# A change to a kernel

A Trainium2 kernel in raw Bass. Each change is traced through the code before it is run; then its result is given, and at the end why.

## The inputs

The reference program's inputs, by name, type and shape:

~~~text
r_user_dense: float32 [2048, 25]
r_user_id: int32 [2048]
r_item_id: int32 [2048]
r_item_category: int32 [2048]
r_item_dur_bkt: int32 [2048]
r_item_dense: float32 [2048, 3]
r_history_seq: int32 [2048, 200]
L0_rec_user_W: float32 [25000, 64]
L0_rec_item_W: float32 [62500, 64]
L0_rec_cat_W: float32 [1000, 16]
L0_rec_dur_W: float32 [20, 8]
L0_rec_hist_W: float32 [62501, 64]
L0_rec_aW0: float32 [256, 64]
L0_rec_ab0: float32 [64]
L0_rec_aW1: float32 [64, 32]
L0_rec_ab1: float32 [32]
L0_rec_aW2: float32 [32, 1]
L0_rec_ab2: float32 [1]
L0_rec_mW0: float32 [244, 256]
L0_rec_mb0: float32 [256]
L0_rec_mW1: float32 [256, 128]
L0_rec_mb1: float32 [128]
L0_rec_mW2: float32 [128, 1]
L0_rec_mb2: float32 [1]
~~~

## The kernel

This version passes the check below. Parts that the changes do not touch are left out, as marked.

~~~python
from contextlib import ExitStack
import concourse.bass as bass
from concourse import mybir
F32 = mybir.dt.float32
I32 = mybir.dt.int32
ALU = mybir.AluOpType
ACT = mybir.ActivationFunctionType
AX = mybir.AxisListType
P = 128
SLOTS = 8
PAIRS = SLOTS // 2
MASKED = -1.0e9
ABSENT = -3.0e9
MIN_CHUNKS = 2
PAD_KEY = 0.25
def build(nc, a, out):
    B, L = a["history"].shape
    LAST = a["hist_W"].shape[0] - 1
    D = a["hist_W"].shape[1]
    G = B // P
    MAXC = L // SLOTS
    T = G * MAXC + 2
    LAST_KEY = -(LAST + 1.0)
    DUMMY = 4
    NK = (G * MAXC + MAXC) * SLOTS
    NU, NI = a["user_W"].shape[0], a["item_W"].shape[0]
    NC_, DC = a["cat_W"].shape
    ND, DD = a["dur_W"].shape
    H1, H2 = a["aW1"].shape
    FU, FI = a["user_dense"].shape[1], a["item_dense"].shape[1]
    M0, M1 = a["mW1"].shape
    X_USER, X_ITEM, X_UD = 0, D, 2 * D
    M_CAT, M_UD = 2 * D, 2 * D + DC + DD
    X_ID = X_UD + FU
    X_POOL = X_ID + FI
    XW = X_POOL + D
    XB = XW - P
    NV = -(-NC_ // P)
    KC = NC_ // NV
    CD = 32
    BF16 = mybir.dt.bfloat16
    N = PAIRS * P
    AW = D + 1
# ... lines 44 to 46 left out
    with ctx:
        def sb(name, shape, dt=F32):
            return ctx.enter_context(nc.sbuf_tensor(name, shape, dt))
        def psum(name, shape):
            return ctx.enter_context(nc.psum_tensor(name, shape, F32))
        def sem(name):
            return ctx.enter_context(nc.semaphore(name))
# ... lines 54 to 67 left out
        gathers_to = sb("gathers_to", [1, T], I32)
# ... lines 69 to 78 left out
        picked = sb("picked", [P, 4, G, G])
        dense_nat = sb("dense_nat", [P, G, FU + FI])
        dense_pick = sb("dense_pick", [P, FU + FI, G])
        probs_pick = sb("probs_pick", [P, G, G])
        probs_nat = sb("probs_nat", [P, G])
        wrap_ids = sb("wrap_ids", [P, 4, G])
        scratch = sb("scratch", [P, G * L])
        in_range = scratch[:, :].rearrange("p (g l) -> p g l", g=G)
        wide = scratch[:, 0:4 * N].rearrange("p (r k n) -> p r k n", r=2, k=2)
        row_count = sb("row_count", [P, G])
        max_col = sb("max_col", [G, 1])
        chunks_i = sb("chunks_i", [G, 1], I32)
        chunks_i2 = sb("chunks_i2", [G, 1], I32)
        chunks_f = sb("chunks_f", [G, 1])
        plan = sb("plan", [1, 64], I32)
        ident = sb("ident", [P, P])
        scan = sb("scan", [G, 2 * G + 1])
        key = sb("key", [P, L])
# ... lines 97 to 125 left out
        x_pe = sb("x_pe", [P, XW])
        xT = sb("xT", [P, 2 * P])
# ... lines 128 to 148 left out
        hl2 = sb("hl2", [H2, 2, N])
        vocab = sb("vocab", [P, NV + 1])
        tab = sb("tab", [P, NV + 1, CD])
        tab_parts = sb("tab_parts", [P, NV + 1, 3 * CD], BF16)
        tab_part = sb("tab_part", [P, NV + 1, CD])
        tab_rest = sb("tab_rest", [P, NV + 1, CD])
        hot = sb("hot", [P, NV + 1, N], BF16)
        cd_T = sb("cd_T", [3 * CD, (G + 1) * P])
        mw_cd = sb("mw_cd", [3 * CD, M0])
        mw0 = sb("mw0", [P, 2, M0])
        mw1 = sb("mw1", [P, 2, M1])
        mw2 = sb("mw2", [P, 1])
        mb0 = sb("mb0", [P, 2])
        mb1 = sb("mb1", [P, 1])
        mb2 = sb("mb2", [P, 1])
        psT = psum("psT", [P, 512])
        psL1 = psum("psL1", [P, 512])
        psL2 = psum("psL2", [P, 512])
        psS = psum("psS", [P, 512])
        psX = psum("psX", [P, 512])
        psM0 = psum("psM0", [P, 512])
# ... lines 170 to 173 left out
        slots_ready = sem("slots_ready")
# ... lines 175 to 178 left out
        hist0_gathered = sem("hist0_gathered")
# ... lines 180 to 184 left out
        pool_zeroed = sem("pool_zeroed")
# ... lines 186 to 198 left out
        last_l3 = sem("last_l3")
        tables_loaded = sem("tables_loaded")
        mlp_loaded = sem("mlp_loaded")
        ids_wide = sem("ids_wide")
        wide_kept = sem("wide_kept")
        hot_ready = sem("hot_ready")
        cd_summed = sem("cd_summed")
        cd_kept = sem("cd_kept")
        dense_step = sem("dense_step")
        plan_ready = sem("plan_ready")
        w_ready = sem("w_ready")
        sorted_ = sem("sorted_")
        sorting = sem("sorting")
        sort_chain = sem("sort_chain")
        prep_step = sem("prep_step")
# ... lines 214 to 234 left out
        xT_done = sem("xT_done")
        xT_ready = sem("xT_ready")
# ... lines 237 to 244 left out
        def grouped(ap):
            return ap.rearrange("(p g) f -> p g f", g=G)
        def load_chunks(eng, g):
            return eng.value_load(plan[0:1, bass.ds(g, 1)], min_val=MIN_CHUNKS, max_val=MAXC)
        def load_before(eng, g):
            return eng.value_load(plan[0:1, bass.ds(g + 32, 1)], min_val=0, max_val=G * MAXC)
        turned = (psT, psX, psM0, psM1)
        last_ps = (psL1, psY)
        block = ctx.enter_context(nc.Block())
        N_CONST, N_WEIGHT, N_DENSE, N_TABLE, N_MLP = 4, 22, 2, 3, 12
        @block.sync
        def _(sp):
            for k in range(4):
                part = slice(k * (G // 4), (k + 1) * (G // 4))
                sp.dma_start(hist_nat[:, part, :], grouped(a["history"])[:, part, :]).then_inc(hist_loaded[k], 16)
            sp.dma_start(lanes[:, :], a["lanes"]).then_inc(consts_loaded, 16)
            sp.dma_start(ident[:, :], a["ident"]).then_inc(consts_loaded, 16)
            sp.dma_start(scan[:, :], a["scan"]).then_inc(consts_loaded, 16)
            sp.dma_start(starts[:, :], a["starts"]).then_inc(consts_loaded, 16)
            sp.dma_start(vocab[:, :], a["vocab"]).then_inc(tables_loaded, 16)
            sp.dma_start(dense_nat[:, :, 0:FU], grouped(a["user_dense"])).then_inc(dense_loaded, 16)
            sp.dma_start(dense_nat[:, :, FU:FU + FI], grouped(a["item_dense"])).then_inc(dense_loaded, 16)
            sp.wait_ge(slots_ready, 2)
            total = sp.value_load(plan[0:1, 32 + G:33 + G], min_val=G * MIN_CHUNKS, max_val=G * MAXC)
            halves = sp.snap((total + 1) // 2)
            for p in range(2):
                sp.wait_ge(sorted_, p + 1)
                sp.dma_start(idx[p][:, :], rows_all[:, p * SLOTS:(p + 1) * SLOTS]).then_inc(idx_loaded[p], 16)
            with sp.Fori(0, halves) as i:
                for p in range(2):
                    count = sp.value_load(gathers_to[0:1, bass.ds(i * 2 + p, 1)], min_val=1, max_val=T * SLOTS)
                    sp.wait_ge(gathered[p], count * 16)
                    sp.sem_inc(landed, 1)
                    sp.wait_ge(sorted_, i * 2 + (3 + p))
                    sp.dma_start(idx[p][:, :], rows_all[:, bass.ds(i * (2 * SLOTS) + (2 + p) * SLOTS, SLOTS)]
                                 ).then_inc(idx_loaded[p], 16)
            sp.sem_inc(landed, 1)
            last = sp.snap(halves * 16 + 16)
            for p in range(2):
                sp.wait_ge(idx_loaded[p], last)
            sp.wait_ge(probs_ready, 2)
            sp.dma_start(out.rearrange("(p g) -> p g", g=G), probs_nat[:, :]).then_inc(stored, 16)
            sp.wait_ge(stored, 16)
        @block.gpsimd
        def _(pool):
            def rows(table, ids, dst):
                return pool.indirect_dma_start(
                    out=dst, out_offset=None, in_=table, in_offset=bass.IndirectOffsetOnAxis(ap=ids, axis=0))
            def slot_row(p, j):
                rows(a["hist_W"], idx[p][:, j:j + 1], hist_in[:, p, j, :]).then_inc(gathered[p], 16)
            pool.memset(vals_all[:, :], LAST_KEY)
            pool.memset(rows_x[:, :, :, :], 1.0)
            pool.memset(hist_in[:, :, :, :], 0.0)
            pool.memset(hist_ids[:, G, :], LAST).then_inc(pool_zeroed, 1)
            pool.wait_ge(pool_zeroed, 1)
            pool.wait_ge(ranks_ready, 1)
            EARLY = 4
            def history(g):
                rows(a["history"], hist_row[:, g:g + 1], hist_ids[:, g, :]
                     ).then_inc(hist_gathered if g else hist0_gathered, 16)
            for g in range(EARLY):
                history(g)
            pool.wait_ge(ids_ready, 1)
            for g in range(G):
                rows(a["item_W"], row_ids[:, 1, g:g + 1], x_all[:, g + 1, X_ITEM:X_ITEM + D]).then_inc(emb_gathered, 16)
            for g in range(EARLY, G):
                history(g)
            for g in range(G):
                rows(a["user_W"], row_ids[:, 0, g:g + 1], x_all[:, g + 1, X_USER:X_USER + D]).then_inc(side_gathered, 16)
            pool.wait_ge(plan_ready, 1)
            pool.wait_ge(zeroed, 1)
            pool.wait_ge(slots_ready, 2)
            total = pool.value_load(plan[0:1, 32 + G:33 + G], min_val=G * MIN_CHUNKS, max_val=G * MAXC)
            with pool.Fori(0, pool.snap((total + 1) // 2)) as i:
# ... lines 319 to 332 left out
        def _(act):
# ... lines 334 to 339 left out
            def load(dst, src):
                act.dma_start(dst, src).then_inc(weights_loaded, 16)
                return 1
# ... lines 343 to 360 left out
            act.dma_start(tab[0:KC, 0:NV, 0:DC], a["cat_W"].rearrange("(k p) f -> p k f", p=KC)
                          ).then_inc(tables_loaded, 16)
            act.dma_start(tab[0:ND, NV, DC:DC + DD], a["dur_W"]).then_inc(tables_loaded, 16)
            mlp_loads = [(mw_cd[k * CD:k * CD + DC + DD, :], a["mW0"][M_CAT:M_UD, :]) for k in range(3)]
            mlp_loads += [(mw0[:, 0, :], a["mW0"][0:P, :]), (mw0[0:XB, 1, :], a["mW0"][M_UD:M_UD + XB, :])]
# ... lines 366 to 372 left out
            assert len(mlp_loads) == N_MLP
            act.sem_inc(copied, 4)
            act.wait_ge(weights_loaded, 16 * n)
            act.wait_ge(setup_pe, 3)
            act.activation(bias_last[:, :], psM0[0:D, 0:1], ACT.Identity, bias=b0[0:D, :]).then_inc(bias_read, 1)
            def keep_wide(r):
                act.wait_ge(ids_wide, r + 1)
                if r >= 2:
                    act.wait_ge(hot_ready, r - 1)
                act.activation(wide[:, r % 2, 0, :], psL1[:, :], ACT.Copy)
                act.activation(wide[:, r % 2, 1, :], psL2[:, :], ACT.Copy).then_inc(wide_kept, 1)
            def keep_cd(r):
                act.wait_ge(cd_summed, r + 1)
                act.activation(cd_T[:, P + r * N:P + (r + 1) * N], psM0[0:3 * CD, :], ACT.Copy).then_inc(cd_kept, 1)
            keep_wide(0)
            keep_wide(1)
            keep_cd(0)
            for r in range(G // 4):
                act.wait_ge(item_turned, r + 1)
                act.activation(itemT[0:D, r * N:(r + 1) * N], turned[r][0:D, :], ACT.Copy).then_inc(item_kept, 1)
            for k in range(G // 4 + 1):
                if k < G // 4:
                    act.wait_ge(last_l1, k + 1)
# ... lines 396 to 399 left out
                if k >= 1:
                    act.wait_ge(last_l2, k)
                    if k >= 3:
                        act.wait_ge(last_l3, k - 2)
                    act.activation(hl2[:, (k - 1) % 2, :], psL2[0:H2, :], ACT.Relu, bias=b1[0:H2, :]
                                   ).then_inc(last_h2, 1)
            keep_cd(1)
            keep_wide(2)
            keep_wide(3)
            keep_cd(2)
            keep_cd(3)
            act.wait_ge(mlp_loaded, 16 * N_MLP)
            def mlp_parts(slot, g1):
                def rows():
                    act.wait_ge(x_ready, g1)
                    act.wait_ge(dense_step, slot * 2 + 1)
                    act.activation(x_pe[:, :], x_all[:, slot, :] if isinstance(slot, int)
                                   else x_all[:, bass.ds(slot, 1), :].rearrange("p o f -> p (o f)"),
                                   ACT.Copy).then_inc(x_copied, 1)
                def transposed_rows():
                    act.wait_ge(xT_done, g1)
                    act.activation(xT[:, 0:P], psX[:, 0:P], ACT.Copy)
                    act.activation(xT[0:XB, P:2 * P], psX[0:XB, P:2 * P], ACT.Copy).then_inc(xT_ready, 1)
                def layer0():
                    act.wait_ge(m0_done, g1)
                    act.activation(m0[:, 0:P], psM0[:, 0:P], ACT.Relu, bias=mb0[:, 0:1])
                    act.activation(m0[:, P:2 * P], psM0[:, P:2 * P], ACT.Relu, bias=mb0[:, 1:2]
                                   ).then_inc(m0_ready, 1)
                def layer1():
                    act.wait_ge(m1_done, g1)
                    act.activation(m1[:, :], psM1[:, 0:P], ACT.Relu, bias=mb1[:, :]).then_inc(m1_ready, 1)
                def logit():
                    act.wait_ge(y_done, g1)
                    dst = logits[:, slot:slot + 1] if isinstance(slot, int) else logits[:, bass.ds(slot, 1)]
                    act.activation(dst, psY[:, 0:1], ACT.Copy).then_inc(y_read, 1)
                return rows, transposed_rows, layer0, layer1, logit
            none = [lambda: None] * 5
            act.sem_inc(weighted, 1)
            act.wait_ge(side_gathered, 16 * G)
            act.wait_ge(pool_zeroed, 1)
            def rows_of(half):
                if isinstance(half, int):
                    return hist_in[:, half, :, :], rows_x[:, half, 0:SLOTS, 0:D]
                return (hist_in[:, bass.ds(half, 1), :, :].rearrange("p o j d -> p (o j) d"),
                        rows_x[:, bass.ds(half, 1), 0:SLOTS, 0:D].rearrange("p o j d -> p (o j) d"))
            def copy_hist(half):
                act.activation(hist_pe[:, :].rearrange("p (j d) -> p j d", d=D), rows_of(half)[0], ACT.Copy
                               ).then_inc(copied, 1)
            def copy_rows(half):
                src, dst = rows_of(half)
                act.activation(dst, src, ACT.Copy).then_inc(copied, 1)
            act.wait_ge(landed, 1)
            copy_hist(0)
            copy_rows(0)
            act.wait_ge(transposed, 1)
            act.activation(hT[:, :], psT[:, :], ACT.Copy).then_inc(hT_ready, 1)
            def chunk(t, mlp=none):
                rows, transposed_rows, layer0, layer1, logit = mlp
# ... lines 458 to 462 left out
                act.wait_ge(l1_done, t + 1)
                act.activation(h1[:, :], psL1[:, :], ACT.Relu, bias=b0[:, :]).then_inc(h1_ready, 1)
                act.wait_ge(pooled, t + 2)
                copy_rows(other)
                transposed_rows()
                act.wait_ge(transposed, t + 2)
                act.activation(hT[:, :], psT[:, :], ACT.Copy).then_inc(hT_ready, 1)
                act.wait_ge(l2_done, t + 1)
                act.activation(h2[:, :], psL2[:, 0:N // 2], ACT.Relu, bias=b1[:, :]).then_inc(h2_ready, 1)
                layer0()
                layer1()
# ... lines 474 to 490 left out
        def _(pe):
            pe.wait_ge(consts_loaded, 16 * N_CONST)
            pe.wait_ge(counts_ready, 1)
            pe.transpose(psX[0:G, 0:P], rank_count[:, :], ident[:, :]).then_inc(setup_pe, 1)
            pe.wait_ge(chunks_ready, 1)
            pe.matmul(psX[0:1, P:P + 2 * G + 1], chunks_f[:, :], scan[:, :], start=True, stop=True
                      )
            pe.matmul(psX[0:G, 2 * P:2 * P + 1], scan[:, G:2 * G], chunks_f[:, :], start=True, stop=True
                      ).then_inc(setup_pe, 1)
            pe.wait_ge(slots_ready, 1)
            pe.matmul(psM1[0:1, 0:T], ones[:, :], in_group[:, :], start=True, stop=True).then_inc(slots_summed, 1)
            pe.wait_ge(w_ready, 1)
            pe.matmul(psM0[0:D, 0:1], w_hist[0:D, 0:D], last_col[:, :], start=True, stop=True
                      ).then_inc(setup_pe, 1)
            def widen(r):
                if r:
                    pe.wait_ge(wide_kept, r)
                for q in range(4):
                    g = 4 * r + q
                    pe.matmul(psL1[:, q * P:(q + 1) * P], rank_rows[:, 2, g:g + 1].broadcast_to([P, P]), ident[:, :],
                              start=True, stop=True)
                    ins = pe.matmul(psL2[:, q * P:(q + 1) * P], rank_rows[:, 3, g:g + 1].broadcast_to([P, P]),
                                    ident[:, :], start=True, stop=True)
                ins.then_inc(ids_wide, 1)
            def look_up(r):
                pe.wait_ge(hot_ready, r + 1)
                if r:
                    pe.wait_ge(cd_kept, r)
                for k in range(NV + 1):
                    rows = KC if k < NV else ND
                    ins = pe.matmul(psM0[0:3 * CD, :], tab_parts[0:rows, k, :], hot[0:rows, k, :],
                                    start=(k == 0), stop=(k == NV))
                ins.then_inc(cd_summed, 1)
            pe.wait_ge(ids_ready, 1)
            widen(0)
            widen(1)
            look_up(0)
            pe.wait_ge(cd_kept, 1)
            pe.wait_ge(emb_gathered, 16 * G)
            pe.wait_ge(bias_read, 1)
            pe.wait_ge(slots_ready, 2)
            for r in range(G // 4):
                for q in range(4):
                    ins = pe.transpose(turned[r][0:D, q * P:(q + 1) * P], x_all[:, 4 * r + q + 1, X_ITEM:X_ITEM + D],
                                       ident[:, :])
                ins.then_inc(item_turned, 1)
            pe.wait_ge(wide_kept, 2)
            for k in range(G // 4 + 2):
                if k < G // 4:
# ... lines 540 to 542 left out
                    pe.matmul(last_ps[k % 2][0:D, :], w_last[:, :], itemT[0:D, k * N:(k + 1) * N],
                              start=True, stop=True).then_inc(last_l1, 1)
                if 0 <= k - 1 < G // 4:
                    pe.wait_ge(last_h1, k)
                    if k >= 2:
                        pe.wait_ge(last_h2, k - 1)
                    pe.matmul(psL2[0:H2, :], w1[0:D, 0:H2], hl1[:, (k - 1) % 2, :], start=True, stop=True
                              ).then_inc(last_l2, 1)
                if k >= 2:
                    pe.wait_ge(last_h2, k - 1)
                    for q in range(4):
                        b = 16 + 4 * (k - 2) + q
                        ins = pe.matmul(psS[:, b:b + 1], hl2[:, (k - 2) % 2, q * P:(q + 1) * P], w2[0:H2, 0:1],
                                        start=True, stop=True)
                    ins.then_inc(last_l3, 1)
            pe.wait_ge(item_low, G // 4)
            look_up(1)
            widen(2)
            widen(3)
            look_up(2)
            look_up(3)
            pe.wait_ge(mlp_loaded, 16 * N_MLP)
            pe.wait_ge(cd_kept, G // 4)
            def transpose_rows():
                for q in range(PAIRS):
                    ins = pe.transpose(psT[:, q * P:(q + 1) * P], hist_pe[:, q * P:(q + 1) * P], ident[:, :])
                ins.then_inc(transposed, 1)
            def mlp_parts(slot, g1):
                def rows():
                    pe.wait_ge(x_copied, g1)
                    pe.transpose(psX[:, 0:P], x_pe[:, 0:P], ident[:, :])
                    pe.transpose(psX[0:XB, P:2 * P], x_pe[:, P:XW], ident[:, :]).then_inc(xT_done, 1)
                def layer0():
                    pe.wait_ge(xT_ready, g1)
                    for h in range(2):
                        pe.matmul(psM0[:, h * P:(h + 1) * P], mw0[:, 0, h * P:(h + 1) * P], xT[:, 0:P],
                                  start=True, stop=False)
                        pe.matmul(psM0[:, h * P:(h + 1) * P], mw0[0:XB, 1, h * P:(h + 1) * P],
                                  xT[0:XB, P:2 * P], start=False, stop=False)
                        ins = pe.matmul(psM0[:, h * P:(h + 1) * P], mw_cd[:, h * P:(h + 1) * P],
                                        cd_T[:, bass.ds(slot * P, P)], start=False, stop=True)
                    ins.then_inc(m0_done, 1)
                def layer1():
                    pe.wait_ge(m0_ready, g1)
                    for h in range(2):
                        ins = pe.matmul(psM1[:, 0:P], mw1[:, h, :], m0[:, h * P:(h + 1) * P],
                                        start=(h == 0), stop=(h == 1))
                    ins.then_inc(m1_done, 1)
                def logit():
                    pe.wait_ge(m1_ready, g1)
                    pe.matmul(psY[:, 0:1], m1[:, :], mw2[:, :], start=True, stop=True).then_inc(y_done, 1)
                return rows, layer0, layer1, logit
            none = [lambda: None] * 4
            def chunk(t, item, mlp=none):
# ... lines 597 to 601 left out
                pe.wait_ge(pT_ready, t + 1)
                pe.matmul(psL1[:, :], w_prod[:, :], pT[:, :], start=False, stop=True).then_inc(l1_done, 1)
                rows()
                pe.wait_ge(copied, t * 2 + 7)
                transpose_rows()
                pe.wait_ge(h1_ready, t + 1)
                for u in range(2):
                    ins = pe.matmul(psL2[u * 2 * H2:(u + 1) * 2 * H2, 0:2 * P], w1[:, :],
                                    h1[:, u * 2 * P:(u + 1) * 2 * P], start=True, stop=True)
                ins.then_inc(l2_done, 1)
                layer0()
                pe.wait_ge(h2_ready, t + 1)
                pe.wait_ge(scores_read, t + 1)
                for q in range(2):
                    dst = psS[:, 0:SLOTS].rearrange("p (u q e) -> p u q e", u=2, q=2)[:, :, q, :]
                    ins = pe.matmul(dst, h2[:, q * P:(q + 1) * P],
                                    w2[:, :].rearrange("p (u e) -> p u e", u=2), start=True, stop=True)
                ins.then_inc(scored, 1)
                layer1()
                logit()
# ... lines 622 to 635 left out
        def _(dve):
            step = [0]
            def chain(ins):
                step[0] += 1
                ins.then_inc(setup_dve, 1)
                dve.wait_ge(setup_dve, step[0])
            dve.memset(x_all[:, 0, :], 0.0)
            dve.memset(e9[:, :], 1.0)
            dve.memset(ones[:, :], 1.0)
            dve.memset(neg_max[:, :], 0.0)
            for w in (w_hist, w_diff, w_prod, w1, w2, mw_cd):
                dve.memset(w[:, :], 0.0)
            dve.memset(cd_T[:, 0:P], 0.0)
            dve.memset(tab[:, :, :], 0.0)
            dve.memset(last_row[:, D:AW], 1.0)
            dve.memset(logits[:, :], 0.0)
            dve.memset(plan[:, :], DUMMY)
            dve.memset(last_score[:, G:G + 1], 0.0).then_inc(zeroed, 1)
            dve.wait_ge(zeroed, 1)
            for k in range(4):
                part = slice(k * (G // 4), (k + 1) * (G // 4))
                dve.wait_ge(hist_loaded[k], 16)
                chain(dve.tensor_scalar(in_range[:, part, :], hist_nat[:, part, :], float(LAST), None, ALU.is_lt))
                ins = dve.tensor_reduce(row_count[:, part], in_range[:, part, :], AX.X, ALU.add)
            chain(ins)
            dve.wait_ge(consts_loaded, 16 * N_CONST)
# ... lines 662 to 699 left out
            chain(dve.tensor_copy(plan[:, 0:G], psX[0:1, P:P + G]))
            dve.tensor_copy(plan[:, 32:33 + G], psX[0:1, P + G:P + 2 * G + 1]).then_inc(plan_ready, 1)
            dve.wait_ge(plan_ready, 1)
            chain(dve.tensor_scalar(before_slots[:, :], psX[0:G, 2 * P:2 * P + 1], float(SLOTS), None, ALU.mult))
# ... lines 704 to 706 left out
            chain(dve.tensor_scalar(in_group[:, :], in_group[:, :], 0.0, float(SLOTS), ALU.max, ALU.min))
            dve.tensor_tensor(in_group[:, :], in_group[:, :], in_later[:, :], ALU.add).then_inc(slots_ready, 1)
            dve.wait_ge(slots_summed, 1)
            chain(dve.tensor_scalar(slots_of[:, :], psM1[0:1, 0:T], 1.0, None, ALU.max))
            dve.sem_inc(slots_ready, 1)
            PREP = 8
            def prepare(g, n0):
                ids = hist_ids[:, bass.ds(g, 1), :].rearrange("p o l -> p (o l)")
                dve.wait_ge(prep_step, n0)
                dve.tensor_scalar(key_wrap[:, :], ids, 0.0, float(LAST + 1), ALU.is_lt, ALU.mult
                                  ).then_inc(prep_step, 1)
                dve.wait_ge(prep_step, n0 + 1)
                dve.tensor_tensor(key_row[:, :], ids, key_wrap[:, :], ALU.add).then_inc(prep_step, 1)
                dve.wait_ge(prep_step, n0 + 2)
                dve.tensor_scalar(key_wrap[:, :], key_row[:, :], 0.0, float(LAST), ALU.max, ALU.min
                                  ).then_inc(prep_step, 1)
                dve.wait_ge(prep_step, n0 + 3)
                dve.tensor_scalar(key_row[:, :], key_wrap[:, :], -1.0, -1.0, ALU.mult, ALU.add
                                  ).then_inc(prep_step, 1)
                dve.tensor_scalar(pen_pad[:, :], ids, 0.0, PAD_KEY, ALU.is_equal, ALU.mult
                                  ).then_inc(prep_step, 1)
                dve.wait_ge(prep_step, n0 + 5)
                dve.tensor_tensor(key[:, :], key_row[:, :], pen_pad[:, :], ALU.add).then_inc(prep_step, 1)
                dve.wait_ge(prep_step, n0 + 6)
                dve.tensor_scalar(key_row[:, :], key[:, :], LAST_KEY, None, ALU.is_le).then_inc(prep_step, 1)
                dve.wait_ge(prep_step, n0 + 7)
                dve.tensor_reduce(n_last[:, bass.ds(g, 1)], key_row[:, :], AX.X, ALU.add).then_inc(prep_step, 1)
            def sort_step(k):
                flat = bass.ds(k * SLOTS, SLOTS)
                dve.max(top8[:, :], key[:, :]).then_inc(sort_chain, 1)
                dve.wait_ge(sort_chain, k * 3 + 1)
                dve.tensor_scalar(rows_all[:, flat], top8[:, :], -1.0, -1.0, ALU.mult, ALU.add
                                  ).then_inc(sorted_, 1)
                dve.tensor_scalar(vals_all[:, flat], top8[:, :], 1.0, None, ALU.mult).then_inc(sort_chain, 1)
                dve.match_replace(key[:, :], top8[:, :], key[:, :], LAST_KEY).then_inc(sort_chain, 1)
                dve.wait_ge(sort_chain, k * 3 + 3)
                dve.sem_inc(sorting, 1)
# ... lines 744 to 756 left out
            START = 4
            def start_score(g, n0):
                n = n_last[:, bass.ds(g, 1)]
                dve.tensor_scalar(has_last[:, :], n, 0.0, None, ALU.is_gt).then_inc(prep_step, 1)
                dve.wait_ge(prep_step, n0 + 1)
                dve.tensor_scalar(has_pen[:, :], has_last[:, :], -ABSENT, ABSENT, ALU.mult, ALU.add
                                  ).then_inc(prep_step, 1)
                dve.tensor_tensor(last_kept[:, :], last_score[:, bass.ds(g, 1)], has_last[:, :], ALU.mult
                                  ).then_inc(prep_step, 1)
                dve.wait_ge(prep_step, n0 + 3)
                dve.tensor_tensor(last_start[:, bass.ds(g, 1)], last_kept[:, :], has_pen[:, :], ALU.add
                                  ).then_inc(prep_step, 1)
            dve.wait_ge(weights_loaded, 16 * (N_WEIGHT + 4))
            dve.tensor_tensor(w_hist[:, :], w_hist[:, :], w_diff[:, :], ALU.add)
            dve.tensor_scalar(w_item[D:P, :], w_item[D:P, :], -1.0, None, ALU.mult)
            chain(dve.tensor_tensor(w_tmp[:, :], w_item[0:D, 0:D], w_diff_lo[:, :], ALU.subtract))
            dve.scalar_tensor_tensor(out=w_last[:, :], in0=w_prod[0:D, 0:D], scalar=last_col[:, :],
                                     in1=w_tmp[:, :], op0=ALU.mult, op1=ALU.add).then_inc(w_ready, 1)
            chain(dve.tensor_copy(sums[0][:, :], slots_of[:, :]))
            shift, k = 2, 0
            while shift < T:
                dve.tensor_copy(sums[1 - k][:, 0:shift], sums[k][:, 0:shift])
                chain(dve.tensor_tensor(sums[1 - k][:, shift:T], sums[k][:, shift:T], sums[k][:, 0:T - shift],
                                        ALU.add))
                shift, k = 2 * shift, 1 - k
            dve.tensor_copy(gathers_to[:, :], sums[k][:, :]).then_inc(slots_ready, 1)
            dve.wait_ge(tables_loaded, 16 * N_TABLE)
            rest = tab
            for k in range(3):
                part = tab_parts[:, :, k * CD:(k + 1) * CD]
                chain(dve.tensor_copy(part, rest[:, :, :]))
                if k < 2:
                    chain(dve.tensor_copy(tab_part[:, :, :], part))
                    chain(dve.tensor_tensor(tab_rest[:, :, :], rest[:, :, :], tab_part[:, :, :], ALU.subtract))
                    rest = tab_rest
            def find_ids(r):
                dve.wait_ge(wide_kept, r + 1)
                if r:
                    dve.wait_ge(cd_summed, r)
                for k in range(NV + 1):
                    ins = dve.tensor_scalar(hot[:, k, :], wide[:, r % 2, k // NV, :], vocab[:, k:k + 1], None,
                                            ALU.is_equal)
                ins.then_inc(hot_ready, 1)
            find_ids(0)
            for r in range(G // 4):
                dve.wait_ge(item_kept, r + 1)
                dve.tensor_copy(itemT[D:P, r * N:(r + 1) * N], turned[r][0:D, :]).then_inc(item_low, 1)
            find_ids(1)
            PER_GROUP = PREP + 4 + START
            dve.sem_inc(prep_step, 1)
            FIRST = 1
            dve.wait_ge(pool_zeroed, 1)
            dve.wait_ge(hist0_gathered, 16)
            with dve.Fori(0, 1) as z:
                n_first, k_first = load_chunks(dve, z), load_before(dve, z)
                prepare(z, z + FIRST)
                dve.wait_ge(prep_step, z + (FIRST + PREP))
                dve.sem_inc(sorting, 1)
                with dve.Fori(0, n_first) as c:
                    sort_step(k_first + c)
            dve.wait_ge(last_l3, G // 4)
            chain(dve.tensor_scalar(last_score[:, 0:G], psS[:, 16:16 + G], b2[:, :], None, ALU.add))
            find_ids(2)
            find_ids(3)
            dve.wait_ge(dense_loaded, 16 * N_DENSE)
            dve.sem_inc(scores_read, 1)
            dve.sem_inc(pooled, 1)
            dve.sem_inc(dense_step, 1)
            dve.wait_ge(hist_gathered, 16 * (G - 1))
            def times_item(g, t):
                item = itemT[:, bass.ds(g * P, P)].rearrange("p (o n) -> p o n", o=1).broadcast_to([P, PAIRS, P])
                dve.wait_ge(hT_ready, t + 1)
                dve.tensor_tensor(pT[:, :].rearrange("p (q n) -> p q n", q=PAIRS),
                                  psT[:, :].rearrange("p (q n) -> p q n", q=PAIRS), item, ALU.mult
                                  ).then_inc(pT_ready, 1)
            def sum_before(t, half, other):
                dve.wait_ge(weighted, t + 1)
                dve.wait_ge(copied, t * 2 + 4)
                dve.wait_ge(pooled, t + 1)
                dve.tensor_tensor(prod[:, :, :],
                                  rows_x[:, bass.ds(other, 1), :, :].rearrange("p o j f -> p (o j) f"),
                                  e9[:, :].rearrange("p (j o) -> p j o", o=1).broadcast_to([P, SLOTS + 1, AW]),
                                  ALU.mult).then_inc(soft_step, 1)
                dve.wait_ge(soft_step, t * 3 + 1)
                dve.tensor_reduce(rows_x[:, bass.ds(half, 1), SLOTS, :].rearrange("p o f -> p (o f)"),
                                  prod[:, :, :].rearrange("p j f -> p f j"), AX.X, ALU.add).then_inc(pooled, 1)
            def softmax(t):
                flat = bass.ds(t * SLOTS, SLOTS)
                dve.wait_ge(scored, t + 1)
                dve.scalar_tensor_tensor(out=score9[:, 0:SLOTS], in0=psS[:, 0:SLOTS], scalar=b2[:, :],
                                         in1=keep_all[:, flat], op0=ALU.add, op1=ALU.mult
                                         ).then_inc(scores_read, 1)
                dve.wait_ge(scores_read, t + 2)
                dve.tensor_tensor(score9[:, 0:SLOTS], score9[:, 0:SLOTS], pen_all[:, flat], ALU.add
                                  ).then_inc(soft_step, 1)
                dve.wait_ge(soft_step, t * 3 + 3)
                dve.tensor_reduce(neg_max[:, :], score9[:, :], AX.X, ALU.max, negate=True).then_inc(masked, 1)
            def go_on(g, t, half, other):
                times_item(g, t)
                sum_before(t, half, other)
                dve.tensor_scalar(score9[:, SLOTS:SLOTS + 1], neg_max[:, :], -1.0, None, ALU.mult
                                  ).then_inc(soft_step, 1)
            def pick_dense(g):
                dve.wait_ge(dense_step, g * 2 + 1)
                dve.tensor_tensor(dense_pick[:, :, :], dense_nat[:, :, :].rearrange("p g f -> p f g"),
                                  is_at[:, bass.ds(g, 1), :].broadcast_to([P, FU + FI, G]), ALU.mult
                                  ).then_inc(dense_step, 1)
                dve.wait_ge(dense_step, g * 2 + 2)
                dve.tensor_reduce(x_all[:, bass.ds(g + 1, 1), X_UD:X_POOL].rearrange("p o f -> p (o f)"),
                                  dense_pick[:, :, :], AX.X, ALU.add).then_inc(dense_step, 1)
            def finish(slot, half, t, n0):
                acc = rows_x[:, bass.ds(half, 1), SLOTS, :].rearrange("p o f -> p (o f)")
                dve.wait_ge(pooled, t + 2)
                dve.reciprocal(inv_sum[:, :], acc[:, D:AW]).then_inc(fin_step, 1)
                dve.wait_ge(fin_step, n0 + 1)
                dst = x_all[:, slot, X_POOL:XW] if isinstance(slot, int) else \
                    x_all[:, bass.ds(slot, 1), X_POOL:XW].rearrange("p o f -> p (o f)")
                dve.tensor_scalar(dst, acc[:, 0:D], inv_sum[:, :], None, ALU.mult).then_inc(x_ready, 1)
                return acc
            with dve.Fori(0, G) as g:
                before = load_before(dve, g)
                steps = g * PER_GROUP + (FIRST + PREP)
                times_item(g, before)
                start = dve.compute_val(dve.snap(before % 2))
# ... lines 881 to 884 left out
                dve.wait_ge(x_ready, g + 1)
                dve.tensor_scalar(acc, last_row[:, :], n_last[:, bass.ds(g, 1)], None, ALU.mult).then_inc(fin_step, 1)
                dve.wait_ge(prep_step, steps + 8)
                dve.tensor_scalar(score9[:, SLOTS:SLOTS + 1], last_start[:, bass.ds(g, 1)], 1.0, None, ALU.mult
# ... lines 889 to 894 left out
                pick_dense(g)
                prepare(g + 1, steps + 8)
                next_before = dve.value_load(plan[0:1, bass.ds(g + 33, 1)], min_val=0, max_val=G * MAXC)
                dve.wait_ge(prep_step, steps + 8 + PREP)
                dve.sem_inc(sorting, 1)
                sort_step(next_before + 0)
                softmax(t)
                sort_step(next_before + 1)
                chunks = load_chunks(dve, g)
                next_chunks = dve.value_load(plan[0:1, bass.ds(g + 1, 1)], min_val=MIN_CHUNKS, max_val=MAXC)
                with dve.Fori(2, chunks) as c:
                    t = dve.snap(before + c)
                    half = dve.compute_val(dve.snap(t % 2))
                    go_on(g, t, half, dve.compute_val(dve.snap((t + 1) % 2)))
                    with dve.If(c < next_chunks):
                        sort_step(next_before + c)
                    softmax(t)
                with dve.If(chunks < next_chunks):
                    with dve.Fori(chunks, next_chunks) as c:
                        sort_step(next_before + c)
            with dve.Fori(0, 1) as z:
                total = dve.value_load(plan[0:1, bass.ds(z + (32 + G), 1)], min_val=G * MIN_CHUNKS, max_val=G * MAXC)
# ... lines 917 to 924 left out
_NAMES = {
# ... lines 926 to 931 left out
def kernel(**inputs):
# ... lines 933 to 941 left out
    lanes = np.tile(np.arange(groups + 1, dtype=np.float32), (P, 1))
# ... lines 943 to 945 left out
    rows = arrays["cat_W"].shape[0] // pieces
    vocab = np.arange(P, dtype=np.float32)[:, None] + np.float32(rows) * np.arange(pieces + 1, dtype=np.float32)
# ... lines 948 to 950 left out
    arrays["starts"] = np.tile(np.arange(t, dtype=np.float32) * SLOTS, (groups, 1))
    args = {k: nc.dram_tensor(f"in_{k}", v.shape, mybir.dt.from_np(v.dtype), kind="ExternalInput").ap()
            for k, v in arrays.items()}
    out = nc.dram_tensor("out_y", [arrays["history"].shape[0]], F32, kind="ExternalOutput").ap()
# ... lines 955 to 958 left out
~~~

## The check

Each version is built for the chip and then run in the instruction-level simulator with its race detector on. The run must end, and the outputs must be finite and agree with the reference within bounds. A version can fail by a data race, a semaphore race, a deadlock, NaN or inf, wrong values, a read of memory that it has not written, or a refusal by the build. The simulator fills memory that was never written with NaN and refuses most reads of bytes that still belong to an earlier tile.

## Change 1, to the kernel above

~~~diff
--- before.py
+++ after.py
@@ -82,9 +82,9 @@
         probs_pick = sb("probs_pick", [P, G, G])
         probs_nat = sb("probs_nat", [P, G])
         wrap_ids = sb("wrap_ids", [P, 4, G])
-        scratch = sb("scratch", [P, G * L])
-        in_range = scratch[:, :].rearrange("p (g l) -> p g l", g=G)
-        wide = scratch[:, 0:4 * N].rearrange("p (r k n) -> p r k n", r=2, k=2)
+        scratch = sb("scratch", [P, max(G * L, 2 * G * P)])
+        in_range = scratch[:, 0:G * L].rearrange("p (g l) -> p g l", g=G)
+        wide = scratch[:, 0:2 * G * P].rearrange("p (k b) -> p k b", k=2)
         row_count = sb("row_count", [P, G])
         max_col = sb("max_col", [G, 1])
         chunks_i = sb("chunks_i", [G, 1], I32)
@@ -152,8 +152,8 @@
         tab_parts = sb("tab_parts", [P, NV + 1, 3 * CD], BF16)
         tab_part = sb("tab_part", [P, NV + 1, CD])
         tab_rest = sb("tab_rest", [P, NV + 1, CD])
-        hot = sb("hot", [P, NV + 1, N], BF16)
-        cd_T = sb("cd_T", [3 * CD, (G + 1) * P])
+        hot = sb("hot", [P, NV + 1, P], BF16)
+        cd_T = sb("cd_T", [3 * CD, P])
         mw_cd = sb("mw_cd", [3 * CD, M0])
         mw0 = sb("mw0", [P, 2, M0])
         mw1 = sb("mw1", [P, 2, M1])
@@ -202,8 +202,6 @@
         ids_wide = sem("ids_wide")
         wide_kept = sem("wide_kept")
         hot_ready = sem("hot_ready")
-        cd_summed = sem("cd_summed")
-        cd_kept = sem("cd_kept")
         dense_step = sem("dense_step")
         plan_ready = sem("plan_ready")
         w_ready = sem("w_ready")
@@ -264,7 +262,7 @@
             sp.dma_start(vocab[:, :], a["vocab"]).then_inc(tables_loaded, 16)
             sp.dma_start(dense_nat[:, :, 0:FU], grouped(a["user_dense"])).then_inc(dense_loaded, 16)
             sp.dma_start(dense_nat[:, :, FU:FU + FI], grouped(a["item_dense"])).then_inc(dense_loaded, 16)
-            sp.wait_ge(slots_ready, 2)
+            sp.wait_ge(slots_ready, 3)
             total = sp.value_load(plan[0:1, 32 + G:33 + G], min_val=G * MIN_CHUNKS, max_val=G * MAXC)
             halves = sp.snap((total + 1) // 2)
             for p in range(2):
@@ -377,16 +375,10 @@
             act.activation(bias_last[:, :], psM0[0:D, 0:1], ACT.Identity, bias=b0[0:D, :]).then_inc(bias_read, 1)
             def keep_wide(r):
                 act.wait_ge(ids_wide, r + 1)
-                if r >= 2:
-                    act.wait_ge(hot_ready, r - 1)
-                act.activation(wide[:, r % 2, 0, :], psL1[:, :], ACT.Copy)
-                act.activation(wide[:, r % 2, 1, :], psL2[:, :], ACT.Copy).then_inc(wide_kept, 1)
-            def keep_cd(r):
-                act.wait_ge(cd_summed, r + 1)
-                act.activation(cd_T[:, P + r * N:P + (r + 1) * N], psM0[0:3 * CD, :], ACT.Copy).then_inc(cd_kept, 1)
+                act.activation(wide[:, 0, r * N:(r + 1) * N], psL1[:, :], ACT.Copy)
+                act.activation(wide[:, 1, r * N:(r + 1) * N], psL2[:, :], ACT.Copy).then_inc(wide_kept, 1)
             keep_wide(0)
             keep_wide(1)
-            keep_cd(0)
             for r in range(G // 4):
                 act.wait_ge(item_turned, r + 1)
                 act.activation(itemT[0:D, r * N:(r + 1) * N], turned[r][0:D, :], ACT.Copy).then_inc(item_kept, 1)
@@ -403,11 +395,8 @@
                         act.wait_ge(last_l3, k - 2)
                     act.activation(hl2[:, (k - 1) % 2, :], psL2[0:H2, :], ACT.Relu, bias=b1[0:H2, :]
                                    ).then_inc(last_h2, 1)
-            keep_cd(1)
             keep_wide(2)
             keep_wide(3)
-            keep_cd(2)
-            keep_cd(3)
             act.wait_ge(mlp_loaded, 16 * N_MLP)
             def mlp_parts(slot, g1):
                 def rows():
@@ -419,7 +408,8 @@
                 def transposed_rows():
                     act.wait_ge(xT_done, g1)
                     act.activation(xT[:, 0:P], psX[:, 0:P], ACT.Copy)
-                    act.activation(xT[0:XB, P:2 * P], psX[0:XB, P:2 * P], ACT.Copy).then_inc(xT_ready, 1)
+                    act.activation(xT[0:XB, P:2 * P], psX[0:XB, P:2 * P], ACT.Copy)
+                    act.activation(cd_T[:, :], psX[0:3 * CD, 2 * P:3 * P], ACT.Copy).then_inc(xT_ready, 1)
                 def layer0():
                     act.wait_ge(m0_done, g1)
                     act.activation(m0[:, 0:P], psM0[:, 0:P], ACT.Relu, bias=mb0[:, 0:1])
@@ -512,20 +502,9 @@
                     ins = pe.matmul(psL2[:, q * P:(q + 1) * P], rank_rows[:, 3, g:g + 1].broadcast_to([P, P]),
                                     ident[:, :], start=True, stop=True)
                 ins.then_inc(ids_wide, 1)
-            def look_up(r):
-                pe.wait_ge(hot_ready, r + 1)
-                if r:
-                    pe.wait_ge(cd_kept, r)
-                for k in range(NV + 1):
-                    rows = KC if k < NV else ND
-                    ins = pe.matmul(psM0[0:3 * CD, :], tab_parts[0:rows, k, :], hot[0:rows, k, :],
-                                    start=(k == 0), stop=(k == NV))
-                ins.then_inc(cd_summed, 1)
             pe.wait_ge(ids_ready, 1)
             widen(0)
             widen(1)
-            look_up(0)
-            pe.wait_ge(cd_kept, 1)
             pe.wait_ge(emb_gathered, 16 * G)
             pe.wait_ge(bias_read, 1)
             pe.wait_ge(slots_ready, 2)
@@ -556,13 +535,10 @@
                                         start=True, stop=True)
                     ins.then_inc(last_l3, 1)
             pe.wait_ge(item_low, G // 4)
-            look_up(1)
             widen(2)
             widen(3)
-            look_up(2)
-            look_up(3)
             pe.wait_ge(mlp_loaded, 16 * N_MLP)
-            pe.wait_ge(cd_kept, G // 4)
+            pe.wait_ge(wide_kept, G // 4)
             def transpose_rows():
                 for q in range(PAIRS):
                     ins = pe.transpose(psT[:, q * P:(q + 1) * P], hist_pe[:, q * P:(q + 1) * P], ident[:, :])
@@ -571,7 +547,13 @@
                 def rows():
                     pe.wait_ge(x_copied, g1)
                     pe.transpose(psX[:, 0:P], x_pe[:, 0:P], ident[:, :])
-                    pe.transpose(psX[0:XB, P:2 * P], x_pe[:, P:XW], ident[:, :]).then_inc(xT_done, 1)
+                    pe.transpose(psX[0:XB, P:2 * P], x_pe[:, P:XW], ident[:, :])
+                    pe.wait_ge(hot_ready, slot + 1)
+                    for k in range(NV + 1):
+                        rows = KC if k < NV else ND
+                        ins = pe.matmul(psX[0:3 * CD, 2 * P:3 * P], tab_parts[0:rows, k, :], hot[0:rows, k, :],
+                                        start=(k == 0), stop=(k == NV))
+                    ins.then_inc(xT_done, 1)
                 def layer0():
                     pe.wait_ge(xT_ready, g1)
                     for h in range(2):
@@ -580,7 +562,7 @@
                         pe.matmul(psM0[:, h * P:(h + 1) * P], mw0[0:XB, 1, h * P:(h + 1) * P],
                                   xT[0:XB, P:2 * P], start=False, stop=False)
                         ins = pe.matmul(psM0[:, h * P:(h + 1) * P], mw_cd[:, h * P:(h + 1) * P],
-                                        cd_T[:, bass.ds(slot * P, P)], start=False, stop=True)
+                                        cd_T[:, :], start=False, stop=True)
                     ins.then_inc(m0_done, 1)
                 def layer1():
                     pe.wait_ge(m0_ready, g1)
@@ -645,7 +627,7 @@
             dve.memset(neg_max[:, :], 0.0)
             for w in (w_hist, w_diff, w_prod, w1, w2, mw_cd):
                 dve.memset(w[:, :], 0.0)
-            dve.memset(cd_T[:, 0:P], 0.0)
+            dve.memset(hot[:, :, :], 0.0).then_inc(hot_ready, 1)
             dve.memset(tab[:, :, :], 0.0)
             dve.memset(last_row[:, D:AW], 1.0)
             dve.memset(logits[:, :], 0.0)
@@ -772,6 +754,18 @@
             chain(dve.tensor_tensor(w_tmp[:, :], w_item[0:D, 0:D], w_diff_lo[:, :], ALU.subtract))
             dve.scalar_tensor_tensor(out=w_last[:, :], in0=w_prod[0:D, 0:D], scalar=last_col[:, :],
                                      in1=w_tmp[:, :], op0=ALU.mult, op1=ALU.add).then_inc(w_ready, 1)
+            PER_GROUP = PREP + 4 + START
+            dve.sem_inc(prep_step, 1)
+            FIRST = 1
+            dve.wait_ge(pool_zeroed, 1)
+            dve.wait_ge(hist0_gathered, 16)
+            with dve.Fori(0, 1) as z:
+                n_first, k_first = load_chunks(dve, z), load_before(dve, z)
+                prepare(z, z + FIRST)
+                dve.wait_ge(prep_step, z + (FIRST + PREP))
+                dve.sem_inc(sorting, 1)
+                with dve.Fori(0, n_first) as c:
+                    sort_step(k_first + c)
             chain(dve.tensor_copy(sums[0][:, :], slots_of[:, :]))
             shift, k = 2, 0
             while shift < T:
@@ -789,36 +783,13 @@
                     chain(dve.tensor_copy(tab_part[:, :, :], part))
                     chain(dve.tensor_tensor(tab_rest[:, :, :], rest[:, :, :], tab_part[:, :, :], ALU.subtract))
                     rest = tab_rest
-            def find_ids(r):
-                dve.wait_ge(wide_kept, r + 1)
-                if r:
-                    dve.wait_ge(cd_summed, r)
-                for k in range(NV + 1):
-                    ins = dve.tensor_scalar(hot[:, k, :], wide[:, r % 2, k // NV, :], vocab[:, k:k + 1], None,
-                                            ALU.is_equal)
-                ins.then_inc(hot_ready, 1)
-            find_ids(0)
             for r in range(G // 4):
                 dve.wait_ge(item_kept, r + 1)
                 dve.tensor_copy(itemT[D:P, r * N:(r + 1) * N], turned[r][0:D, :]).then_inc(item_low, 1)
-            find_ids(1)
-            PER_GROUP = PREP + 4 + START
-            dve.sem_inc(prep_step, 1)
-            FIRST = 1
-            dve.wait_ge(pool_zeroed, 1)
-            dve.wait_ge(hist0_gathered, 16)
-            with dve.Fori(0, 1) as z:
-                n_first, k_first = load_chunks(dve, z), load_before(dve, z)
-                prepare(z, z + FIRST)
-                dve.wait_ge(prep_step, z + (FIRST + PREP))
-                dve.sem_inc(sorting, 1)
-                with dve.Fori(0, n_first) as c:
-                    sort_step(k_first + c)
             dve.wait_ge(last_l3, G // 4)
             chain(dve.tensor_scalar(last_score[:, 0:G], psS[:, 16:16 + G], b2[:, :], None, ALU.add))
-            find_ids(2)
-            find_ids(3)
             dve.wait_ge(dense_loaded, 16 * N_DENSE)
+            dve.wait_ge(wide_kept, G // 4)
             dve.sem_inc(scores_read, 1)
             dve.sem_inc(pooled, 1)
             dve.sem_inc(dense_step, 1)
@@ -864,6 +835,12 @@
                 dve.wait_ge(dense_step, g * 2 + 2)
                 dve.tensor_reduce(x_all[:, bass.ds(g + 1, 1), X_UD:X_POOL].rearrange("p o f -> p (o f)"),
                                   dense_pick[:, :, :], AX.X, ALU.add).then_inc(dense_step, 1)
+            def find_ids(g):
+                dve.wait_ge(xT_done, g + 1)
+                for k in range(NV + 1):
+                    ins = dve.tensor_scalar(hot[:, k, :], wide[:, k // NV, bass.ds(g * P, P)], vocab[:, k:k + 1],
+                                            None, ALU.is_equal)
+                ins.then_inc(hot_ready, 1)
             def finish(slot, half, t, n0):
                 acc = rows_x[:, bass.ds(half, 1), SLOTS, :].rearrange("p o f -> p (o f)")
                 dve.wait_ge(pooled, t + 2)
@@ -900,6 +877,7 @@
                 sort_step(next_before + 0)
                 softmax(t)
                 sort_step(next_before + 1)
+                find_ids(g)
                 chunks = load_chunks(dve, g)
                 next_chunks = dve.value_load(plan[0:1, bass.ds(g + 1, 1)], min_val=MIN_CHUNKS, max_val=MAXC)
                 with dve.Fori(2, chunks) as c:
~~~

### Trace

**Step 1. The hunks in order.**
1. `scratch` becomes `max(G*L, 2*G*P)` columns. `in_range` is a slice of it, and `wide` goes from `[P,2,2,N]` to `[P,2,G*P]`.
2. `hot` shrinks to 128 columns per plane, and `cd_T` to `[96,128]`.
3. `cd_summed` and `cd_kept` are removed.
4. SP waits for `slots_ready` 3 instead of 2.
5. ACT: `keep_wide` writes by r without a reuse wait, and `keep_cd` is gone. `transposed_rows` also copies `psX[0:96,256:384]` to `cd_T`.
6. PE: `look_up` is gone. `rows()` waits for `hot_ready` and runs NV+1 matmuls into psX, `layer0` reads `cd_T[:, :]`, and `wide_kept` 4 replaces `cd_kept` 4.
7. DVE: a memset of `hot` increments `hot_ready`. The first sort moves ahead of the prefix sums. `find_ids(g)` goes into the group loop, and a `wide_kept` wait is added.

**Step 2. Sizes.** `turned` has four banks and `keep_wide(3)` is called, so G = 16 and N = 512. `wide` takes 2*16*128 = 4096 floats, 16384 bytes. The old `wide` slice needed 2048 columns inside `G*L`, so G*L >= 2048 and growth is at most 8192 bytes. `cd_T` drops from 17*128*4 = 8704 bytes to 512, which frees 8192, and `hot` frees (NV+1)*768 more. The total does not grow. `in_range` stays G*L wide, so its rearrange is exact.

**Step 3. Can `wide` meet live `in_range` data?** r=0 writes columns 0..511 and 2048..2559; r=3 writes 1536..2047 and 3584..4095. All follow `ids_wide`, which follows `pe.wait_ge(ids_ready, 1)`. The printed reader of `in_range` is the `row_count` reduce, closed by `chain(ins)` before the constants wait. The lines that raise `ids_ready` are left out; the printed users come earlier in setup. Each r has its own columns, so the removed reuse wait on `hot_ready` guards nothing now.

**Step 4. psL1 and psL2.** Does dropping the look-ups expose them? `widen(1)` waits for `wide_kept` 1, and the last-item layers wait for `wide_kept` 2. At k=5 PE waits for `last_h2` 4, the final ACT read of psL2, and `last_h1` 4 was awaited at k=4. Then `widen(2)` waits for `wide_kept` 2 and `widen(3)` for 3. The main chunks follow `pe.wait_ge(wide_kept, G // 4)`. Both banks are free at each new write.

**Step 5. psM0 and the other turned banks.** `look_up(0)` and its `cd_kept` wait no longer precede the item transposes. The remaining earlier psM0 reader is the ACT `bias_last`, and `pe.wait_ge(bias_read, 1)` stays. psX's plan reads end before `slots_ready` 1, and psM1's `slots_of` read is chained before `slots_ready` 2, which PE awaits. After the items, `item_low` 4 covers the DVE reads and, because DVE waited for `item_kept`, the ACT reads too.

**Step 6. The moved first sort.** It needs `hist0_gathered`, `pool_zeroed` and the plan. Pool issues the gather after `ranks_ready`, raised earlier on DVE in lines left out; no printed step makes that wait on a later DVE item. `w_ready` is raised before the sort, so PE and ACT proceed. `setup_dve` numbering is untouched because the sort uses `prep_step` and `sort_chain`. `prep_step` still starts with one `sem_inc` and `prepare(z, z + FIRST)` uses base 1.

**Step 7. `gathers_to`.** Can SP now read it before it is written? Formerly `sorted_` 1 and 2 implied it was complete; now sorting precedes it. The increments are `in_group` (1), `sem_inc` (2) and the copy into `gathers_to` (3). SP waits for 3, so its `value_load` sees written bytes. DVE reaches that copy without anything from SP's later part. The Pool loop is partly left out; its index tables come from SP DMAs issued after that wait. Closed by `sp.wait_ge(slots_ready, 3)`.

**Step 8. `tab_parts` before the first look-up.** `hot_ready` reaches 1 at the setup memset, long before `tab_parts` exists, so slot 0's wait for 1 does not order that read. Another edge is needed. DVE ends every `tab_parts` write with `chain`, which waits for completion, and only afterwards issues the `itemT` copies raising `item_low`. PE runs `pe.wait_ge(item_low, G // 4)` before any `rows()`. The read is ordered, and zero `hot` times finite parts gives zero, matching the old zero block. Every row is initialised through the `tab` memset.

**Step 9. `hot` counts.** The memset gives 1 and `find_ids(g)` gives g+2. Slot s needs s+1: slot 0 uses 1, slot 1 uses 2 (`find_ids(0)`), slot 8 uses 9 (`find_ids(7)`), slot 16 uses 17 (`find_ids(15)`). The ids match: slot g+1 formerly read columns (g+1)*P of a `cd_T` whose group data began at P, now `wide` columns g*P. For reuse, `find_ids(g)` waits for `xT_done` g+1, raised by the last look-up matmul of slot g. The Trainium skill states that MATMULs complete in program order, so all reads of `hot` are over.

**Step 10. Can that wait hang?** The calls passing `slot` to chunks are left out. `finish` and the `x_ready` g+1 wait sit in group g, with MIN_CHUNKS = 2, so slot g belongs to one of the first two chunks. DVE runs `softmax(t)` for the second before `find_ids(g)`, and it waits for `scored`, which PE raises after `rows()`. ACT's copy needs `dense_step` 2g+1, supplied by `pick_dense(g-1)`. PE's `hot_ready` g+1 came from group g-1. No cycle appears.

**Step 11. psX in the loop.** It receives columns 0..127, 128..255 and 256..383, in one 2 KiB bank. The k=0 `start=True` clears has_written for the bank; the transposes do not accumulate later, so their data stays. k=1..NV add on columns 256..383 with nothing in between. ACT reads only after `xT_done`, now on the final matmul. PE's next psX write follows its earlier `xT_ready` wait in `layer0`, and that increment is now on the third ACT copy, so no collision is left.

**Step 12. `cd_T`.** PE reads it after `xT_ready` g1. ACT rewrites it after the next `xT_done`, which PE raises after the previous `layer0` matmuls. All 96x128 elements are written first.

**Step 13. Operands and names.** `hot[:, k, :]` and `wide[:, k // NV, bass.ds(g * P, P)]` are both `[P,128]`, in SBUF, starting at partition 0; dynamic slices with `g * P` already occur on `itemT`. The local `rows` inside `rows()` shadows only the function's own name, and the outer return still gives the function. `wide` is complete for DVE by `dve.wait_ge(wide_kept, G // 4)`, whose PE side needs `item_low`, raised earlier.

**Step 14. Weighing.** No fault stands. The riskiest new access is slot 0's read of `tab_parts`, which `hot_ready` 1 does not protect; `pe.wait_ge(item_low, G // 4)` closes it. Next is the overwrite of `hot`, closed by `dve.wait_ge(xT_done, g + 1)`. Residual doubt lies in the left-out chunk calls and Pool loop. The forecast is a pass.

Verdict before the run: it passes the check (chance of passing: 87 in 100).

### Result

The version passed the check.

## Why change 1 passed

A near version read memory that it had not written, or went out of bounds:

~~~text
RuntimeError: Attempt to read data for sbuf tensor gathers_to (id: 21) accessed memory that's uninitialized
~~~

From that version to this one:

~~~diff
--- before.py
+++ after.py
@@ -263,5 +263,5 @@
             sp.dma_start(dense_nat[:, :, 0:FU], grouped(a["user_dense"])).then_inc(dense_loaded, 16)
             sp.dma_start(dense_nat[:, :, FU:FU + FI], grouped(a["item_dense"])).then_inc(dense_loaded, 16)
-            sp.wait_ge(slots_ready, 2)
+            sp.wait_ge(slots_ready, 3)
             total = sp.value_load(plan[0:1, 32 + G:33 + G], min_val=G * MIN_CHUNKS, max_val=G * MAXC)
             halves = sp.snap((total + 1) // 2)
~~~

The moved first sort is the tender place. Before the change, DVE wrote `gathers_to` and only later ran the first `sort_step` calls, so SP's `sp.wait_ge(sorted_, p + 1)` stood after that write in practice. Now the sort comes before the prefix sums over `sums`. `sorted_` can reach 2 while `gathers_to` is still empty, and SP then runs `sp.value_load(gathers_to[0:1, bass.ds(i * 2 + p, 1)], ...)`.

`slots_ready` has three increments: the `in_group` add, `dve.sem_inc(slots_ready, 1)`, and `dve.tensor_copy(gathers_to[:, :], sums[k][:, :]).then_inc(slots_ready, 1)`. Only the third says that the table exists. `sp.wait_ge(slots_ready, 3)` waits for it. The near version differs only in waiting for 2, and its message names an uninitialized read of `gathers_to`, which is that load.

The rule comes from the code: the awaited count must include the writer's own increment, or a later one that implies the write is complete, as `sorted_` did before the change. The other risks close too: `item_low` 4 follows the chained `tab_parts` writes, `hot_ready` s+1 matches slot s, and `dve.wait_ge(xT_done, g + 1)` guards the reuse of `hot`.

The trace in hindsight. The forecast was right. Step 7 decided it: it counted the three `slots_ready` increments and tied the third to `gathers_to`, which the near version's message bears out. Steps 8, 9 and 12 close three other new accesses: `item_low` 4, counts 1 to 17 for slots 0 to 16, and `xT_ready` before `cd_T` is read. Steps 3, 6, 7 and 10 rested partly on left-out lines: the increments of `ids_ready` and `ranks_ready`, the Pool loop and the chunk calls. The passing run settles the doubts about a hang in the simulator for the tested inputs; the order on a chip is not run. Step 14 ranked `tab_parts` as riskiest, while the near version broke at `gathers_to`.

To carry over. When a block that another engine's wait relied on is moved ahead of a table's producer, list what that wait used to imply and check that the reader now awaits a count that includes the table writer's own increment, or a later one that implies the write is complete.
